# A change to a kernel

A Trainium2 kernel in raw Bass. Each change is traced through the code before it is run; then its result is given, and at the end why.

## The inputs

From the reference program:

~~~python
kernel_name = 'mk_macaron_d2_jaxref_r4_a55e92'
~~~

The reference program's inputs, by name, type and shape:

~~~text
L0_attn_x: float32 [8, 1024, 256]
L0_attn_W_qkv: float32 [256, 768]
L0_attn_W_o: float32 [256, 256]
L0_ffn_W_r: float32 [256, 256]
L0_ffn_W_k: float32 [256, 256]
L0_ffn_W_v: float32 [256, 256]
L0_ffn_mu_r: float32 [256]
L0_ffn_mu_k: float32 [256]
L1_attn_Wq: float32 [256, 256]
L1_attn_Wk: float32 [256, 256]
L1_attn_Wv: float32 [256, 256]
L1_attn_Wo: float32 [256, 256]
L1_ffn_W: float32 [256, 256]
L1_ffn_Wp: float32 [64, 256]
L1_ffn_bp: float32 [64]
L1_ffn_sim: float32 [64, 4]
L1_ffn_temp: float32 [1]
L1_ffn_Wd0: float32 [1, 256]
L1_ffn_Wu0: float32 [256, 1]
L1_ffn_Wd1: float32 [2, 256]
L1_ffn_Wu1: float32 [256, 2]
L1_ffn_Wd2: float32 [4, 256]
L1_ffn_Wu2: float32 [256, 4]
L1_ffn_Wd3: float32 [8, 256]
L1_ffn_Wu3: float32 [256, 8]
~~~

## The kernel

This version passes the check below. Parts that the changes do not touch are left out, as marked.

~~~python
import math
from contextlib import ExitStack
import numpy as np
import concourse.bass as bass
from concourse import mybir
F32 = mybir.dt.float32
F32R = mybir.dt.float32r
I32 = mybir.dt.int32
BF16 = mybir.dt.bfloat16
ALU = mybir.AluOpType
ACT = mybir.ActivationFunctionType
AX = mybir.AxisListType.X
P = 128
B, T, D = 8, 1024, 256
NB = B
H, DK = 16, 16
NT = T // P
KT = D // P
NP2 = NT // 2
CH = 512
NC = T // CH
# ... lines 22 to 48 left out
def macaron(nc, a, out):
    ctx = ExitStack()
    with ctx:
# ... lines 52 to 76 left out
        xnT = [sb(f"xnT{c}", [P, KT, PAD + CH])[:] for c in range(NC)]
# ... lines 78 to 81 left out
        ypv = sb("ypv", [P, NC, CH])
        yst = sb("yst", [P, NC, 4, G * DK])
        yrec = sb("yrec", [P, NC, G, G])
# ... lines 85 to 88 left out
        stats = sb("stats", [P, 2 * NC, 4, 6])
        mv = sb("mv", [P, 2 * NC, 4, 2])
        varep = sb("varep", [P, 2 * NC, 4])
        rstd = sb("rstd", [P, 2 * NC, 4])
# ... lines 93 to 98 left out
        arena = sb("arena", [P, 93 * KB // 2])
# ... lines 100 to 119 left out
        xns = ar(35, 4, D)
# ... lines 121 to 130 left out
        xnsq = ar(16, 4, D)
        yG = [ar(0, 4, D), ar(4, 4, D)]
        xnsG = yG
        yT1 = [ar(16, KT, CH), ar(20, KT, CH)]
        xnTG = yT1
        xt = ar(27, NC, 4, D)
# ... lines 137 to 160 left out
        with nc.allow_non_contiguous_dma(reason="small weights, once"), nc.Block() as block:
            @block.sync
            def _(sp):
                def load(dst, src):
                    sp.dma_start(dst, src).then_inc(w_in, 16)
# ... lines 166 to 170 left out
                for c in range(NC):
# ... lines 172 to 240 left out
            def _(act):
                n = 10
                def load(dst, src):
                    nonlocal n
                    act.dma_start(dst, src).then_inc(w_in, 16)
# ... lines 246 to 264 left out
            def _(dve):
# ... lines 266 to 271 left out
                nc.vector.tensor_scalar(mu[:, :, 1, :], mu[:, :, 0, :], -1.0, 1.0, ALU.mult, ALU.add).then_inc(w_dve, 1)
                nc.vector.tensor_scalar(rsim[0:PROJ, 4, 1:2], rsim[0:PROJ, 1, 0:1], math.log(1.0 / 0.01), None,
                                        ALU.min).then_inc(w_dve, 1)
                nc.vector.tensor_tensor(rsim[0:PROJ, 3], rsim[0:PROJ, 0], rsim[0:PROJ, 0], ALU.mult).then_inc(w_dve, 1)
# ... lines 276 to 294 left out
                nc.vector.scalar_tensor_tensor(out=rsim[0:PROJ, 7], in0=rsim[0:PROJ, 0], scalar=rsim[0:PROJ, 4, 0:1],
                                               in1=rsim[0:PROJ, 5], op0=ALU.mult, op1=ALU.mult).then_inc(w_dve, 1)
# ... lines 297 to 301 left out
                nc.vector.tensor_scalar(rbp[0:PROJ, :], ones[0:PROJ, :], rsim[0:PROJ, 2, 0:1], None, ALU.mult).then_inc(w_dve, 1)
# ... lines 303 to 309 left out
                for k in range(KT):
                    nc.vector.scalar_tensor_tensor(out=wk[:, k], in0=kmean[:, k].unsqueeze(2).broadcast_to([P, H, DK]),
                                                   scalar=-1.0 / DK, in1=wk[:, k], op0=ALU.mult, op1=ALU.add)
        stream_names = "ln rs xn xu es ep ea".split()
# ... lines 314 to 318 left out
        for n in stream_names:
            s[n] = [sem(f"{n}{q}") for q in range(2 * NC)]
        for n in chunk_names:
            s[n] = [sem(f"{n}{c}") for c in range(NC)]
# ... lines 323 to 325 left out
        tunits = [(c, kb, hp) for c in range(NC) for kb in range(4 * (c + 1)) for hp in range(2)]
# ... lines 327 to 361 left out
        sums_at = {SX + NTU * g + (10, NTU + 2)[c]: (g, c) for g in range(NG * NB) for c in range(NC)}
# ... lines 363 to 375 left out
        if True:
            with nc.Block() as block:
# ... lines 378 to 403 left out
                def xv(q):
                    return xnT[q][:, :, PAD:PAD + CH] if q < NC else xnTG[q - NC]
                def xq(q):
                    return x[:, 4 * q:4 * q + 4] if q < NC else xt[:, q - NC]
                def weave(core, front, tail, lag=0):
                    live = []
                    for tick in range(NTICK):
                        for b in range(NB):
                            for c in range(NC):
                                if F_AT[b][c] == tick:
                                    live.append((c, front(c, b)))
                                if G_AT[b][c] == tick:
                                    live.append((NC + c, tail(NC + c, b)))
# ... lines 417 to 420 left out
                        for q in range(2 * NC):
# ... lines 422 to 424 left out
                            if at is not None and q < NC:
                                core(at, 1 + q)
                def ln_pe(q, b, n, src):
                    yield from idle(3)
                    nc.tensor.wait_ge(s["xn"][q], 4 * norms(q, b, n) + 4)
# ... lines 430 to 436 left out
                def norms(q, b, n):
                    return 5 * b + n if q < NC else b
# ... lines 439 to 441 left out
                def ffn_pe(c, b, f):
                    yield from ln_pe(c, b, 2 * f, xns)
# ... lines 444 to 481 left out
                def lin_pe(c, b):
                    xn = xv(c)
                    yield from ln_pe(c, b, 1, xns)
                    xT_ready(nc.tensor, c, b, 1)
                    for m in range(KT):
                        bk = f_take(c, b, "q", m)
                        for k in range(KT):
                            last = mm(bk, wqkv[:, k, m * P:(m + 1) * P], xn[:, k], start=k == 0, stop=k == KT - 1)
                        last.then_inc(s["f_full"], 1)
                        yield
                    for j in range(4):
                        bk = f_take(c, b, "kv", j)
                        for k in range(KT):
                            last = mm(bk, xn[:, k, j * P:(j + 1) * P], wqkv[:, k, D:3 * D], start=k == 0, stop=k == KT - 1)
# ... lines 496 to 576 left out
                def exp_pe(q, b, n):
                    xn = xv(q)
                    e = 1 if q == 3 else 0
                    yield from ln_pe(q, b, n, xns if q < NC else xnsG[q - NC])
                    xT_ready(nc.tensor, q, b, n)
                    bk = f_take(q, b, "rt")
                    for t in range(4):
                        for k in range(KT):
                            last = mm(bk[:, t * RS:t * RS + RW], xn[:, k, t * P:(t + 1) * P], wroute[:, k], start=k == 0,
# ... lines 586 to 594 left out
                    for p in range(2):
                        bk = f_take(q, b, "up", p)
                        for i in range(2):
                            t = 2 * p + i
                            for k in range(KT):
                                mm(bk[:, i * D:(i + 1) * D], xn[:, k, t * P:(t + 1) * P], wf1[:, k], start=k == 0, stop=False)
# ... lines 601 to 604 left out
                def qkv_pe(c, b):
                    xn = xv(c)
                    yield from ln_pe(c, b, 4, xnsq)
                    xT_ready(nc.tensor, c, b, 4)
                    def heads(w, qk, m):
                        bk = f_take(c, b, "qk", qk, m)
                        for k in range(KT):
                            last = mm(bk, w[:, k, m * P:(m + 1) * P], xn[:, k], start=k == 0, stop=k == KT - 1)
# ... lines 613 to 616 left out
                    for p in range(2):
                        bk = f_take(c, b, "v1", p)
                        for i in range(2):
                            for k in range(KT):
                                last = mm(bk[:, i * D:(i + 1) * D], xn[:, k, (2 * p + i) * P:(2 * p + i + 1) * P], wv1[:, k],
# ... lines 622 to 634 left out
                def tail_pe(q, b):
                    c = q - NC
# ... lines 637 to 649 left out
                        for i in range(2):
                            for k in range(KT):
                                last = mm(bk[:, i * D:(i + 1) * D], yT1[c][:, k, (2 * p + i) * P:(2 * p + i + 1) * P], wo1[:, k],
                                          start=k == 0, stop=k == KT - 1)
                        last.then_inc(s["f_full"], 1)
                        yield
                    yield
                    yield from exp_pe(q, b, 0)
                    yield
                def score(g, i):
                    h, blocks = sunits[i]
                    b_ = slot(g, h // 2)
                    nc.tensor.wait_ge(stack_in[b_], 16 * ND * loads(g, h // 2))
                    bk = r_take("s", g, i)
                    for qb, k0, n, col in blocks:
                        last = mm(bk[:, col:col + n], stq[b_][:, h % 2, qb * P:(qb + 1) * P], stk[b_][:, h % 2, k0:k0 + n],
                                  start=True, stop=True)
                    last.then_inc(s["r_full"], 1)
                def tscore(u):
                    g, i = divmod(u, NTU)
                    c, kb, hp = tunits[i]
                    if i == 0:
                        nc.tensor.wait_ge(max_in[g % 2], 64 * (g // 2 + 1))
                    n = width(c, kb)
                    b_ = slot(g, hp)
                    for j in range(2):
                        if u >= 1:
                            nc.tensor.wait_ge(s["exp_done"], 2 * u + j - 1)
                        mm(ps(j)[:, 0:n], stk[b_][:, j, kb * P:(kb + 1) * P],
                                  stq[b_][:, j, (c + 1) * CH - n:(c + 1) * CH], start=True, stop=True).then_inc(
                                      s["t_ps"], 1)
                def values(u):
                    g, i = divmod(u, NTU)
                    c, kb, _ = tunits[i]
                    yu = NC * g + c
                    n = width(c, kb)
                    if g % NG == 0 and kb % 4 == 0:
                        nc.tensor.wait_ge(s["v_in"], 32 * (g // NG) + 16 * (kb // 4 + 1))
                    nc.tensor.wait_ge(s["exp_done"], 2 * u + 2)
                    if i in DIAG:
                        nc.tensor.wait_ge(s["causal"], len(DIAG) * g + DIAG.index(i) + 1)
                    if kb == 0 and yu >= 1:
                        nc.tensor.wait_ge(s["ypv_done"], yu)
                    for j in range(G):
                        at = VP * (G * (g % NG) + j)
                        last = mm(ps(2)[HP * j:HP * (j + 1), CH - n:CH], vsm[:, kb, at:at + HP], pexp[:, (u - 1 + j // 2) % NPX, j % 2, 0:n],
                                  start=kb == 0, stop=kb == 4 * c + 3, tile_position=(0, HP * j))
                    last.then_inc(s["pv_done"], 1)
                def core_pe(t, part):
                    u = t - SX
                    if part == 0 and 0 <= u + 1 < NU * NB:
                        tscore(u + 1)
                    if part == 1 and u % 2 == 0 and 2 <= u < NU * NB + 1:
                        values(u - 1)
                    if (t, part) in score_at:
                        score(*score_at[t, part])
                    if part == 2 and t in y_tr_at:
                        g, c = y_tr_at[t]
                        nc.tensor.wait_ge(s["ypv_done"], NC * g + c + 1)
                        bk = r_take("y", g, c)
                        for k in range(4):
                            last = nc.tensor.transpose(bk[:, k * P:(k + 1) * P], ypv[:, c, k * P:(k + 1) * P], ident[:])
                        last.then_inc(s["r_full"], 1)
                    if part == 2 and t in max_tr_at:
                        g = max_tr_at[t]
                        nc.tensor.wait_ge(s["mx_comb"], g + 1)
                        bk = r_take("m", g)
                        nc.tensor.transpose(bk[0:G * NT, 0:P], mxa[:, g % 2], ident[:]).then_inc(s["r_full"], 1)
                @block.tensor
                def _(pe):
                    weave(core_pe, front_pe, tail_pe)
                def ln_dve(q, b, n, dst, ready):
                    xs = xq(q)
                    ready()
                    for t in range(4):
                        nc.vector.bn_stats(stats[:, q, t], xs[:, t]).then_inc(s["ln"][q], 1)
                    nc.vector.wait_ge(s["ln"][q], 8 * norms(q, b, n) + 4)
                    for t in range(4):
                        nc.vector.bn_aggr(mv[:, q, t], stats[:, q, t]).then_inc(s["ln"][q], 1)
                    yield
# ... lines 730 to 736 stand in the diff
                    yield
                    yield
                def updated(q, b, n):
                    nc.vector.wait_ge(s["xu"][q], 4 * b + n)
                def ffn_dve(c, b, f):
                    def ready():
                        if f:
                            for p in range(2):
                                f_gone(nc.vector, c, b, "lo", p)
                        elif b:
                            nc.vector.wait_ge(s["xin"][c], 16 * b)
                        else:
                            nc.vector.wait_ge(w_x[c], 16)
                    yield from ln_dve(c, b, 2 * f, xns, ready)
                    yield
                    for m, (xm, name) in enumerate(((xmA, "mixk"), (xmB, "mixr"))):
                        for k in range(KT):
                            nc.vector.wait_ge(s[name][c], 4 * b + 2 * f + k + 1)
                            nc.vector.scalar_tensor_tensor(out=xm[:, :, k], in0=xv(c)[:, k].rearrange("p (h t) -> p h t", h=2),
                                                           scalar=mu[:, m, 0, k:k + 1], in1=xm[:, :, k], op0=ALU.mult,
                                                           op1=ALU.add).then_inc(s["mix"][c], 1)
                        yield
                    yield from idle(4)
                    for p in range(2):
                        f_gone(nc.vector, c, b, "r", f, p)
                        f_filled(nc.vector, c, b, "o", f, p)
                        tv = th[:, p].rearrange("p t c -> p (t c)")
                        nc.vector.scalar_tensor_tensor(out=tv, in0=tv, scalar=1.0, in1=f_bank(c, b, "o", f, p), op0=ALU.add,
                                                       op1=ALU.mult).then_inc(f_freed(c, b, "o", f, p), 1)
                        f_gone(nc.vector, c, b, "o", f, p)
                        xs = xq(c)[:, 2 * p:2 * p + 2]
                        nc.vector.scalar_tensor_tensor(out=xs, in0=th[:, p], scalar=0.25, in1=xs, op0=ALU.mult,
                                                       op1=ALU.add).then_inc(s["xu"][c], 1)
                        yield
                def rsqrt(y, v, tmp, done, count):
                    end = count + NEWTON - 1
                    def then(ins):
                        nonlocal count
                        count += 1
                        ins.then_inc(done, 1)
                        nc.vector.wait_ge(done, count)
                    then(nc.vector.tensor_scalar(tmp.bitcast(I32), v.bitcast(I32), 1, None, ALU.logical_shift_right))
                    then(nc.vector.tensor_scalar(y.bitcast(I32), tmp.bitcast(I32), -1.0, float(0x5f3759df), ALU.mult, ALU.add))
                    for _ in range(3):
                        then(nc.vector.scalar_tensor_tensor(out=tmp, in0=y, scalar=-0.5, in1=y, op0=ALU.mult, op1=ALU.mult))
                        then(nc.vector.tensor_tensor(tmp, tmp, v, ALU.mult))
                        then(nc.vector.scalar_tensor_tensor(out=y, in0=tmp, scalar=1.5, in1=y, op0=ALU.add, op1=ALU.mult))
                    assert count == end
                NEWTON = 12
                def lin_dve(c, b):
                    yield from ln_dve(c, b, 1, xns, lambda: updated(c, b, 2))
                    yield from idle(4)
                    for j in range(4):
                        nc.vector.wait_ge(s["ksq"][c], 4 * b + j + 1)
                        nc.vector.reduce_sum(kvar[:, j], ksq[:, j % 2].rearrange("p (h d) -> p h d", h=H), AX).then_inc(s["kvar"][c], 1)
                        yield
                    nc.vector.wait_ge(s["kvar"][c], 4 * b + 4)
                    kvf, krf, ktf = (v[:].rearrange("p t h -> p (t h)") for v in (kvar, krs, ktmp))
                    nc.vector.tensor_scalar(kvf, kvf, EPS, None, ALU.add).then_inc(s["newton"][c], 1)
                    nc.vector.wait_ge(s["newton"][c], NEWTON * b + 1)
                    rsqrt(krf, kvf, ktf, s["newton"][c], NEWTON * b + 1)
                    yield
                    def masked(j):
                        if c == 0 and j == 0 and b >= 3:
                            for o in range(NC):
                                nc.vector.wait_ge(s["xout"][o], 16 * (b - 2))
                        elif c == 0 and j == 0 and b:
                            nc.vector.wait_ge(s["qkout"][1], 64 * b)
                        for i in range(2):
                            f_filled(nc.vector, c, b, "sc", j, i)
                            nc.vector.tensor_tensor(scm[:, i].rearrange("p (j c) -> p j c", j=G),
                                                    f_bank(c, b, "sc", j, i).rearrange("p (j c) -> p j c", j=G),
                                                    mask01[:].unsqueeze(1).broadcast_to([P, G, P]), ALU.mult).then_inc(
                                                        f_freed(c, b, "sc", j, i), 1)
                    def state(j):
                        t = 4 * c + j
                        if t == NT - 1:
                            return
                        f_filled(nc.vector, c, b, "st", j)
                        if t >= 2:
                            nc.vector.wait_ge(s["st"], 6 * b + t - 1)
                        nc.vector.tensor_tensor(smask if t else ssb[:, 0],
                                                f_bank(c, b, "st", j)[:, 0:D].rearrange("p (k c) -> p k c", k=KT),
                                                bdmask[:].rearrange("p h d -> p (h d)").unsqueeze(1).broadcast_to([P, KT, P]),
                                                ALU.mult).then_inc(f_freed(c, b, "st", j), 1)
                    def added(p):
                        f_filled(nc.vector, c, b, "lo", p)
                        xs = xq(c)[:, 2 * p:2 * p + 2]
                        nc.vector.tensor_tensor(xs, xs, f_bank(c, b, "lo", p).rearrange("p (t c) -> p t c", t=2), ALU.add).then_inc(
# ... lines 826 to 837 left out
                def exp_dve(q, b, n, ready):
# ... lines 839 to 852 left out
                    yield from ln_dve(q, b, n, xns if q < NC else xnsG[q - NC], ready)
# ... lines 854 to 867 left out
                    then(nc.vector.tensor_tensor(row(0), row(0), over(one(1)), ALU.mult))
                    then(nc.vector.reduce_max(one(2), row(0), AX))
                    then(nc.vector.tensor_tensor(row(1), row(0), over(one(2)), ALU.subtract))
                    yield
                    then(nc.vector.tensor_scalar(row(2), row(1), 0.0, None, ALU.is_equal))
                    then(nc.vector.tensor_tensor(row(2), row(2), first[:].unsqueeze(1).broadcast_to([P, 4, NE]), ALU.mult))
# ... lines 874 to 879 left out
                    then(nc.vector.tensor_tensor(row(5), row(3), over(one(5)), ALU.mult))
                    f_gone(nc.vector, q, b, "rt")
                    r0 = 0
                    for k, r in enumerate(RANKS):
                        dv = dg[:, e, :, r0:r0 + r]
                        then(nc.vector.tensor_tensor(dv, dv, row(5)[:, :, k:k + 1].broadcast_to([P, 4, r]), ALU.mult), False)
# ... lines 886 to 888 left out
                    for p in range(2):
                        f_filled(nc.vector, q, b, "up", p)
                        xs = xq(q)[:, 2 * p:2 * p + 2]
                        nc.vector.scalar_tensor_tensor(out=xs, in0=f_bank(q, b, "up", p).rearrange("p (t c) -> p t c", t=2), scalar=0.5,
                                                       in1=xs, op0=ALU.mult, op1=ALU.add).then_inc(f_freed(q, b, "up", p), 1)
# ... lines 894 to 897 left out
                def qkv_dve(c, b):
# ... lines 899 to 901 left out
                    yield from ln_dve(c, b, 4, xnsq, ready)
                    def rope(qk, m):
# ... lines 904 to 906 left out
                        nc.vector.tensor_tensor(ra[:, m], src, ropet[:, m, cs], ALU.mult).then_inc(s["rab"][c], 1)
                        nc.vector.tensor_tensor(rb[:, 1 - m], src, ropet[:, 3 - m, cs], ALU.mult).then_inc(f_freed(c, b, "qk", qk, m), 1)
                    def low(qk):
# ... lines 910 to 914 left out
                        nc.vector.tensor_tensor(rlo.bitcast(F32R), ra, rhi, ALU.subtract).then_inc(s["rlo"][c], 1)
# ... lines 916 to 938 left out
                def tail_dve(q, b):
                    c = q - NC
                    yield from idle(7)
                    for p in range(2):
                        nc.vector.wait_ge(s["gin"][c], 32 * b + 32)
                        f_filled(nc.vector, q, b, "so", p)
                        xs = xq(q)[:, 2 * p:2 * p + 2]
                        nc.vector.tensor_tensor(xs, xs, f_bank(q, b, "so", p).rearrange("p (t c) -> p t c", t=2), ALU.add).then_inc(
# ... lines 947 to 950 left out
                def negate(g):
# ... lines 952 to 955 left out
                    nc.vector.tensor_scalar(mhi[:, g % 2], mt, -1.0, None, ALU.mult).then_inc(s["m_hl"], 1)
                    nc.vector.wait_ge(s["m_hl"], g + 1)
                    nc.vector.scalar_tensor_tensor(out=mlo[:, g % 2], in0=mt, scalar=-1.0, in1=mhi[:, g % 2].bitcast(F32),
                                                   op0=ALU.mult, op1=ALU.subtract).then_inc(s["r_used"], 1)
                def finish(g, c):
                    yu = NC * g + c
# ... lines 962 to 967 left out
                    nc.vector.tensor_tensor(yst[:, c].rearrange("p b (j d) -> p b j d", j=G), yt[:, :, :, 0:DK],
                                            yrec[:, c].unsqueeze(3).broadcast_to([P, 4, G, DK]), ALU.mult).then_inc(s["r_used"], 1)
                def core_dve(t, part):
                    if (t, part) in score_at:
# ... lines 972 to 974 left out
                        for qb, k0, n, col in blocks:
                            dst = mxa[:, g % 2, NT * h + qb:NT * h + qb + 1] if k0 == 0 else mxb[:, g % 2, 4 * h + qb - 4:4 * h + qb - 3]
                            sc = r_bank("s", g, i)[:, col:col + n]
                            if k0 + n == P * (qb + 1):
                                last = nc.vector.tensor_tensor_reduce(out=sc, in0=sc, in1=maskneg[:, CH - n:CH], scale=1.0, scalar=LOWEST,
                                                                      op0=ALU.add, op1=ALU.max, accum_out=dst)
                            else:
                                last = nc.vector.reduce_max(dst, sc, AX)
# ... lines 983 to 1040 left out
                def lin_act(c, b):
# ... lines 1042 to 1067 left out
                    def raw(j):
                        if c == 0 and j == 0 and b >= 3:
                            for o in range(NC):
# ... lines 1071 to 1090 left out
                    yield
                    yield
                def exp_act(q, b, n):
                    e = 1 if q == 3 else 0
                    yield from ln_act(q, b, n)
                    yield from idle(2)
                    nc.scalar.wait_ge(s["es"][q], 17 * b + 1)
                    nc.scalar.activation(psq[e], projb[e], ACT.Square).then_inc(s["ea"][q], 1)
                    yield
                    yield from idle(3)
                    nc.scalar.wait_ge(s["es"][q], 17 * b + 6)
                    nc.scalar.activation(wide[:, e, 4], wide[:, e, 1], ACT.Exp).then_inc(s["ea"][q], 1)
                    yield
                    yield from idle(2)
                    f_filled(nc.scalar, q, b, "dgT")
                    for t in range(4):
                        last = nc.scalar.activation(dgT[e][:, t], f_bank(q, b, "dgT")[:, 0:P], ACT.Copy, scale=tmask[:, t:t + 1])
                    last.then_inc(f_freed(q, b, "dgT"), 1)
                    yield
                    yield from idle(3)
                def qkv_act(c, b):
                    yield from ln_act(c, b, 4)
                    yield from idle(3)
                    def rows(p):
                        if p == 0:
                            nc.scalar.wait_ge(s["vone"][0], b + 1)
                            if c:
                                nc.scalar.wait_ge(s["vout"][0], 16 * b + 16)
                        f_filled(nc.scalar, c, b, "v1", p)
                        nc.scalar.copy(vst[:, 2 * p:2 * p + 2, :, 0:DK],
                                       f_bank(c, b, "v1", p).rearrange("p (t h d) -> p t h d", t=2, h=H)).then_inc(f_freed(c, b, "v1", p), 1)
                    def high(qk):
                        nc.scalar.wait_ge(s["rr"][c], 2 * b + qk + 1)
                        if qk:
                            nc.scalar.wait_ge(s["qkout"][c], 64 * b + 32)
                        elif c:
                            nc.scalar.wait_ge(s["qkout"][0], 64 * b + 64)
                        nc.scalar.copy(rhi.bitcast(F32R), ra).then_inc(s["rhi"][c], 1)
                    rows(0)
                    yield
                    rows(1)
                    high(0)
                    yield
                    yield from idle(3)
                    high(1)
                    yield
                    yield
                def front_act(c, b):
                    yield from ffn_act(c, b, 0)
                    yield from lin_act(c, b)
                    yield from ffn_act(c, b, 1)
                    yield from exp_act(c, b, 3)
                    yield from qkv_act(c, b)
                def tail_act(q, b):
                    c = q - NC
                    yield from idle(5)
                    for k in range(KT):
                        f_filled(nc.scalar, q, b, "yT", k)
                        nc.scalar.copy(yT1[c][:, k], f_bank(q, b, "yT", k)).then_inc(f_freed(q, b, "yT", k), 1)
                    yield
                    yield from idle(3)
                    yield from exp_act(q, b, 0)
                    yield
                def core_act(t, part):
                    u = t - SX
                    if part == 0 and 0 <= u < NU * NB:
                        g, i = divmod(u, NTU)
                        c, kb, hp = tunits[i]
                        n = width(c, kb)
                        if u >= NPX:
                            nc.scalar.wait_ge(s["pv_done"], (u - NPX) // 2 + 1)
                        for j in range(2):
                            nc.scalar.wait_ge(s["t_ps"], 2 * u + j + 1)
                            nc.scalar.activation(pexp[:, u % NPX, j, 0:n], ps(j)[:, 0:n], ACT.Exp, scale=DK ** -0.5).then_inc(s["exp_done"], 1)
                    if part == 0 and t in sums_at:
                        g, c = sums_at[t]
                        nc.scalar.wait_ge(s["pv_done"], (NTU * g + (8 if c == 0 else NTU)) // 2)
                        if g:
                            nc.scalar.wait_ge(s["r_full"], rtab["y", g - 1, c] + 1)
                        nc.scalar.copy(ypv[:, c], ps(2)).then_inc(s["ypv_done"], 1)
# ... lines 1171 to 1186 stand in the diff
                    if c:
                        nc.gpsimd.wait_ge(s["carry"], 2 * b + f + 1)
                    for k in range(KT):
                        nc.gpsimd.tensor_scalar(xmB[:, :, k], xnT[c][:, k, PAD - 1:PAD - 1 + CH].rearrange("p (h t) -> p h t", h=2),
                                                mu[:, 1, 1, k:k + 1], zcol[:], ALU.mult, ALU.add).then_inc(s["mixr"][c], 1)
# ... lines 1192 to 1198 stand in the diff
                    def spread_heads(j):
                        if c == 0 and j == 0 and b >= 3:
                            f_filled(nc.gpsimd, 3, b - 3, "up", 1)
                        if j == 0:
                            for m in range(KT):
                                f_gone(nc.gpsimd, c, b, "q", m)
                        if j >= 2:
                            f_filled(nc.gpsimd, c, b, "sc", j - 2, 3)
                        for o in range(2):
                            nc.gpsimd.tensor_scalar(qbd[:, j % 2, :, o], qT[:, :, j * P:(j + 1) * P], pmask[:, o:o + 1], zcol[:],
                                                    ALU.mult, ALU.add).then_inc(s["qbd"][c], 1)
                    def scaled(j):
                        if j == 0:
                            nc.gpsimd.wait_ge(s["newton"][c], NEWTON * b + NEWTON)
                        f_gone(nc.gpsimd, c, b, "kv", j)
                        v = vlin[:, j].rearrange("p q (s d) -> p q s d", d=DK)[:, :, 0:3:2]
                        nc.gpsimd.tensor_tensor(v, v, krs[:, j].rearrange("p (q s) -> p q s", s=2).unsqueeze(3).broadcast_to([P, H // 2, 2, DK]),
                                                ALU.mult).then_inc(s["vs"][c], 1)
                    def select(j):
                        for i in (2, 3):
                            f_gone(nc.gpsimd, c, b, "sc", j, i)
                            v = scm[:, i].rearrange("p (j c) -> p j c", j=G)
                            nc.gpsimd.affine_select(out=v, in_=v, compare_op=ALU.is_ge, fill=0.0, base=0, pattern=[[0, G], [1, P]],
                                                    channel_multiplier=-1).then_inc(s["sel"][c], 1)
                    def state(j):
                        t = 4 * c + j
                        if t == 0 or t == NT - 1:
                            return
                        f_gone(nc.gpsimd, c, b, "st", j)
                        if t >= 2:
                            nc.gpsimd.wait_ge(s["st"], 6 * b + t - 1)
                            f_filled(nc.gpsimd, (t - 1) // 4, b, "y", (t - 1) % 4)
                        else:
                            f_gone(nc.gpsimd, 0, b, "st", 0)
                        nc.gpsimd.tensor_tensor(ssb[:, t % 2], ssb[:, (t - 1) % 2], smask, ALU.add).then_inc(s["st"], 1)
                    spread_heads(0)
                    yield
                    spread_heads(1)
                    yield
                    for j in range(4):
                        if j == 0:
                            for i in range(4):
                                scaled(i)
                        if j in (1, 2):
                            spread_heads(j + 1)
                        yield
                        yield
                        select(j)
                        state(j)
                        yield
# ... lines 1249 to 1255 stand in the diff
                    nc.gpsimd.wait_ge(s["ep"][q], 2 * b + 1)
                    nc.gpsimd.tensor_tensor(narrow[:, e, 1], narrow[:, e, 0], mhalf[:], ALU.pow).then_inc(s["ep"][q], 1)
# ... lines 1258 to 1264 stand in the diff
                        nc.gpsimd.memset(vst[:, :, :, DK:VP], 1.0).then_inc(s["vone"][0], 1)
                    yield
                    yield
                    def add(qk):
                        nc.gpsimd.wait_ge(s["rab"][c], 4 * b + 2 * qk + 2)
                        for m in range(KT):
                            f_gone(nc.gpsimd, c, b, "qk", qk, m)
                        nc.gpsimd.tensor_tensor(ra, ra, rb, ALU.add).then_inc(s["rr"][c], 1)
                    add(0)
                    yield
                    yield from idle(3)
                    add(1)
                    yield
                    yield from idle(2)
                def front_pool(c, b):
                    yield from ffn_pool(c, b, 0)
                    yield from lin_pool(c, b)
                    yield from ffn_pool(c, b, 1)
                    yield from exp_pool(c, b, 3)
                    yield from qkv_pool(c, b)
                def tail_pool(q, b):
                    yield from idle(9)
                    yield from exp_pool(q, b, 0)
                    yield
                def core_pool(t, part):
                    u = t - SX - 1
                    if part == 0 and 0 <= u < NU * NB and u % NTU in DIAG:
                        nc.gpsimd.wait_ge(s["exp_done"], 2 * u + 2)
                        v = pexp[:, u % NPX, :, 0:P]
                        nc.gpsimd.affine_select(out=v, in_=v, compare_op=ALU.is_ge, fill=0.0, base=0, pattern=[[0, 2], [1, P]],
                                                channel_multiplier=-1).then_inc(s["causal"], 1)
                @block.gpsimd
                def _(pool):
                    weave(core_pool, front_pool, tail_pool)
                def batch_rows(dram, b):
                    return dram[b * 4 * P:(b + 1) * 4 * P]
                def stack_load(g, hp):
                    b, h = g // NG, G * (g % NG) + 2 * hp
                    b_ = slot(g, hp)
                    nc.sync.dma_start(stq[b_][MROW:SROWS].bitcast(F32).rearrange("p h t -> p (h t)"), zero_d).then_inc(stack_in[b_], 16)
                    qr, kr = (batch_rows(d, b).rearrange("(x h) t -> x (h t)", h=H)[:, T * h:T * (h + 2)] for d in (q_d, k_d))
                    for st, r, src in ((stq[b_], 0, qr[0:2 * DK]), (stk[b_], 0, kr[0:2 * DK]), (stq[b_], 2, qr[0:2 * DK]),
                                       (stk[b_], 2, kr[DK:2 * DK]), (stk[b_], 3, kr[0:DK])):
                        nc.sync.dma_start(st[DK * r:DK * r + src.shape[0]].bitcast(F32).rearrange("p h t -> p (h t)"), src).then_inc(
                            stack_in[b_], 16)
                load_at = {}
                for n in range(2 * NG * NB):
                    at = SX - LEAD + n * NTU // 2 - 4
                    if n >= NSLOT:
                        at = max(at, SX + NTU * ((n - NSLOT) // 2 + 1))
                    load_at.setdefault(at, []).append(divmod(n, 2))
                def core_sp(t, part):
                    sp = nc.sync
                    if part:
                        return
                    if t - 1 in max_tr_at:
                        g = max_tr_at[t - 1]
                        sp.wait_ge(s["r_used"], rtab["m", g] + 1)
                        for hp in range(2):
                            for i, m in enumerate((mhi, mlo)):
                                sp.dma_start(stq[slot(g, hp)][MROW + i:MROW + i + 1].bitcast(F32).rearrange("o h t -> o (h t)"),
                                             m[2 * NT * hp:2 * NT * (hp + 1), g % 2].bitcast(F32)).then_inc(max_in[g % 2], 16)
                    if t - 1 in y_tr_at:
                        g, c = y_tr_at[t - 1]
                        b, h = g // NG, G * (g % NG)
                        sp.wait_ge(s["r_used"], rtab["y", g, c] + 1)
                        sp.dma_start(tokens(y_d, b, c)[:, :, DK * h:DK * (h + G)], yst[:, c]).then_inc(s["y_out"][c], 16)
                    for g, hp in load_at.get(t, ()):
                        n = 2 * g + hp
                        b = g // NG
                        for o in range(NC):
                            sp.wait_ge(s["qkout"][o], 64 * b + 64)
                        if n >= NSLOT:
                            old = (n - NSLOT) // 2
                            sp.wait_ge(s["t_ps"], 2 * NTU * (old + 1))
                            sp.wait_ge(max_in[old % 2], 64 * (old // 2 + 1))
                        stack_load(g, hp)
                    for b in range(NB):
                        for k, at in enumerate((SX + NU * b - 7, SX + NU * b + 3)):
                            if t == at:
                                for o in range(NC):
# ... lines 1346 to 1349 left out
                def front_sp(c, b):
# ... lines 1351 to 1364 left out
                    if b + 1 < NB:
                        sp.wait_ge(s["xn"][c], 20 * b + 20)
# ... lines 1367 to 1382 left out
                def tail_sp(q, b):
                    c = q - NC
                    sp = nc.sync
                    for o in range(NC):
# ... lines 1387 to 1389 left out
                    if b:
                        for o in range(NC):
# ... lines 1392 to 1400 left out
                def _(sp):
                    weave(core_sp, front_sp, tail_sp)
                    for c in range(NC):
# ... lines 1404 to 1420 left out
~~~

## The check

Each version is built for the chip and then run in the instruction-level simulator with its race detector on. The run must end, and the outputs must be finite and agree with the reference within bounds. A version can fail by a data race, a semaphore race, a deadlock, NaN or inf, wrong values, a read of memory that it has not written, or a refusal by the build. The simulator fills memory that was never written with NaN and refuses most reads of bytes that still belong to an earlier tile.

## Change 1, to the kernel above

~~~diff
--- before.py
+++ after.py
@@ -730,7 +730,7 @@
                     yield
                     nc.vector.wait_ge(s["ln"][q], 8 * norms(q, b, n) + 8)
                     nc.vector.wait_ge(s["rs"][q], 2 * norms(q, b, n) + 2)
-                    for t in range(4):
+                    for t in range(2):
                         nc.vector.tensor_scalar(dst[:, t], xs[:, t], mv[:, q, t, 0:1], rstd[:, q, t:t + 1], ALU.subtract,
                                                 ALU.mult).then_inc(s["xn"][q], 1)
                     yield
@@ -1171,16 +1171,22 @@
                 @block.scalar
                 def _(act):
                     weave(core_act, front_act, tail_act)
-                def ln_pool(q, b, n):
+                def ln_pool(q, b, n, dst):
+                    xs = xq(q)
                     yield
                     nc.gpsimd.wait_ge(s["ln"][q], 8 * norms(q, b, n) + 8)
                     nc.gpsimd.tensor_scalar(varep[:, q], mv[:, q, :, 1], EPS, None, ALU.add).then_inc(s["rs"][q], 1)
                     nc.gpsimd.wait_ge(s["rs"][q], 2 * norms(q, b, n) + 1)
                     nc.gpsimd.tensor_tensor(rstd[:, q], varep[:, q], mhalf[:], ALU.pow).then_inc(s["rs"][q], 1)
                     yield
+                    nc.gpsimd.wait_ge(s["rs"][q], 2 * norms(q, b, n) + 2)
+                    nc.gpsimd.wait_ge(s["xn"][q], 4 * norms(q, b, n) + 1)
+                    for t in (2, 3):
+                        nc.gpsimd.tensor_scalar(dst[:, t], xs[:, t], mv[:, q, t, 0:1], rstd[:, q, t:t + 1], ALU.subtract,
+                                                ALU.mult).then_inc(s["xn"][q], 1)
                     yield from idle(3)
                 def ffn_pool(c, b, f):
-                    yield from ln_pool(c, b, 2 * f)
+                    yield from ln_pool(c, b, 2 * f, xns)
                     xT_ready(nc.gpsimd, c, b, 2 * f)
                     if b and f == 0 and c == 0:
                         nc.gpsimd.wait_ge(s["vout"][1], 16 * b)
@@ -1192,7 +1198,7 @@
                     yield
                     yield from idle(8)
                 def lin_pool(c, b):
-                    yield from ln_pool(c, b, 1)
+                    yield from ln_pool(c, b, 1, xns)
                     if c == 0:
                         nc.gpsimd.memset(vlin[:, :, :, DK:2 * DK], 0.0).then_inc(s["lz"], 1)
                     yield from idle(7)
@@ -1249,7 +1255,7 @@
                     yield from idle(4)
                 def exp_pool(q, b, n):
                     e = 1 if q == 3 else 0
-                    yield from ln_pool(q, b, n)
+                    yield from ln_pool(q, b, n, xns if q < NC else xnsG[q - NC])
                     yield from idle(4)
                     nc.gpsimd.wait_ge(s["es"][q], 17 * b + 3)
                     nc.gpsimd.tensor_scalar(narrow[:, e, 0], narrow[:, e, 0], 1e-24, None, ALU.max).then_inc(s["ep"][q], 1)
@@ -1258,7 +1264,7 @@
                     yield
                     yield from idle(8)
                 def qkv_pool(c, b):
-                    yield from ln_pool(c, b, 4)
+                    yield from ln_pool(c, b, 4, xnsq)
                     yield
                     if c == 0:
                         nc.gpsimd.wait_ge(s["xu"][1], 4 * b + 4)
~~~

### Trace

1. The diff by hunk.
 - Hunk at 730, `ln_dve`: the normalising loop goes from `range(4)` to `range(2)`. It touches `dst[:, 0:2]`, and VectorE now gives 2 increments of `s["xn"][q]` per norm.
 - Hunk at 1171, `ln_pool`: it gains `dst` and `xs = xq(q)`, waits on `rs` at 2N+2 and on `xn` at 4N+1 (N = `norms(q, b, n)`), and two `tensor_scalar` for t = 2, 3, each incrementing `xn`.
 - `ffn_pool` and `lin_pool` pass `xns`; `exp_pool` passes `xns` or `xnsG[q - NC]`; `qkv_pool` passes `xnsq`.

2. Destinations. VectorE uses `ln_dve(c, b, 2 * f, xns, ready)`, `ln_dve(c, b, 1, xns, ...)`, `xns if q < NC else xnsG[q - NC]`, and `xnsq` for n = 4. The Pool arguments match all four, as do PE's (`ln_pe(c, b, 4, xnsq)` and the rest). Slices 0, 1 come from VectorE and 2, 3 from Pool, so all four are written under the names that PE reads.

3. Counts on `xn`. First norm, q=0, b=0, n=0: N=0, VectorE adds 2, Pool adds 2, and PE waits for 4. Middle, b=3, n=2: N=17, so the count runs from 68 to 72, and PE waits for 72. Last, b=7, n=4: N=39, PE waits for 160 = 40 × 4. Tail streams have N=b; at b=7 the total is 32 and PE waits for 32. `front_sp` waits for 20b+20, which is five norms of 4. Every printed full-count wait keeps its value.

4. Can Pool's wait for 4N+1 be met by the wrong increment? Pool's own two increments for norm N follow the wait in its program, so only VectorE can raise 4N to 4N+1. Could VectorE's norm N start while Pool's increments of norm N-1 are outstanding? For n=1, VectorE passes `updated(c, b, 2)`, which needs `xu` increments made after `f_filled(... "o", f, p)`. PE produces "o" only after `ln_pe` passes the preceding full count. For n=2 the `lo` additions come before, and `lin_pe` starts with the full-count wait. For n=3 and n=4 the updates behind them are likewise PE results of the previous norm. Across batches, VectorE waits for `xin[c]` at 16b; a full wait for 20b+20 is printed in `front_sp` under `if b + 1 < NB`, but the DMA line is left out. Independently, qkv's rope work on VectorE consumes PE output behind its full wait. The 4N base is therefore reached before VectorE starts norm N.

5. Is the PE wait for 4N+4 ambiguous now that two engines increment? Four increments exist for the norm and all four are required, in whatever order they land. Increments of the next norm need PE results from behind this wait, by step 4. No subset can meet it.

6. Reads by the new Pool instructions. `mv[:, q, t, 0:1]` is written by `bn_aggr`; Pool has waited for `ln` at 8N+8, all four aggregations. `rstd[:, q]` is written by Pool's `pow`, which increments `rs` to 2N+2. The Trainium skill's GPSIMD Engine Reference states that consecutive Pool instructions are no barrier between cores, and asks for a semaphore wait where another core's partitions are read. Here each core reads its own partitions, and the added wait for 2N+2 orders the pair as well. `xs[:, 2:4]` was already complete when VectorE's `bn_stats` read it after `ready()`, and `ln` at 8N+8 carries that to Pool.

7. Overwriting `dst`. `xns` is one buffer shared by both chunks and several norms; who tells Pool that PE has finished the previous transposes? Pool has no direct wait on PE. It waits for 4N+1, which is the completion of VectorE's write to `dst[:, 0]` for this same norm. Every wait VectorE made before that write is therefore inherited, `ready()` included. VectorE's earlier accesses to aliased arena bytes are covered too: the skill's PSUM page describes the VectorE queue as strict FIFO, and the increment sits on completion of a later instruction. The same holds for `xnsq` over `ar(16, ...)` and `xnsG` over `yG`. Some `ready` bodies are left out, but the previous VectorE loop wrote slices 2 and 3 after those same waits, with no wait between its four writes. Protection for the whole destination therefore had to precede t=0, so the new wait for the first increment suffices.

8. Overwriting what Pool reads. The next VectorE write of `x` in `ffn_dve` follows `f_filled(... "o" ...)`; `added` follows "lo"; expert updates follow "up". All are PE results behind 4N+4, which includes both Pool completions. Input reload is behind `sp.wait_ge(s["xn"][c], 20 * b + 20)`. `mv` is rewritten by the next norm's `bn_aggr`, behind the same chain. `varep` and `rstd` are rewritten by Pool after its next `ln` wait, which is later again. Arena bytes of `dst` get a new owner only after PE has read them, and PE waited for both writers.

9. Cycle check. In `ln_dve` the normalisation stands after two yields, slot 2. In `ln_pool`, `rstd` is at slot 1 and the new code at slot 2, before `idle(3)`. PE waits at slot 3. Pool slot 2 needs VectorE slot 2, which needs Pool slot 1. For the tail, Pool starts its norm after `idle(9)`; VectorE has `idle(7)` plus two passes, whose yields are in left-out lines. Even if VectorE were in a later slot, it needs only Pool's slot-1 `rs` increments, already issued.

10. Could VectorE, before reaching its slot 2, need Pool work now queued behind the new wait? `weave` visits streams in the same list order on each engine, with core parts between. VectorE work standing earlier depends on Pool work in earlier positions: causal masks are issued by Pool in part 0 while PE's `values` is in part 1. For the unit u-1 both stand in the same tick, with Pool first. The mix products come at Pool's slot 5, after slot 2, and VectorE's use of them follows its own normalisation. VectorE's `weave` call is left out, so its `lag` cannot be seen; the printed stream order shows no back edge. No added yield shifts later Pool stages.

11. Legality. Both inputs and outputs are SBUF, so Pool's lack of PSUM access is not touched. The instruction takes two `[P, 1]` pointer scalars; passing Pool code has `mu[:, 1, 1, k:k + 1], zcol[:]` in the same form. `stats`-side scalars are allocated by `sb` alongside the others and `xs[:, t]` is a `[P, 256]` row like the output. `ALU.subtract` followed by `ALU.mult` is ordinary arithmetic. The skill does not list Pool's permitted operations one by one. Space is unchanged.

12. Values. Each element still gets (x − mean) · rstd. The skill says the ordinary elementwise path on GPSIMD computes in fp32, so at most rounding differs.

13. Weighing. The riskiest access is Pool's write to `xns[:, 2:4]`, shared across streams. It is closed by `nc.gpsimd.wait_ge(s["xn"][q], 4 * norms(q, b, n) + 1)`, which borrows VectorE's ordering, while PE's full-count wait closes the reading side. Residual doubt rests on waits for `xn` in left-out lines and on the hidden VectorE `weave` call. The forecast is that the version passes.

Verdict before the run: it passes the check (chance of passing: 87 in 100).

### Result

The version passed the check. It also gave the right result on a Trainium2 chip.

## Why change 1 passed

A near version failed with a data race:

~~~text
RaceCondition: Single-core race (core 0)
WRITE(arena) without proper synchronization with prior op READ(arena) which is PE instruction #77, but this WRITE is only synchronized with PE instructions through #74.
Prior Instruction I-320 :  PE Matmult out=[dt.float32@bank3_set+768:[[1024, 128], [1, 128]]] in=[dt.float32@ident_set:[[128, 128], [1, 128]], dt.float32@arena_set+9472:[[11904, 128], [1, 128]]] start_tensor_calc=True stop_tensor_calc=True is_transpose=True tile_size=(128, 128) tile_position=(0, 0) 
[cut]
~~~

From that version to this one:

~~~diff
--- before.py
+++ after.py
@@ -1181,4 +1181,5 @@
                     yield
                     nc.gpsimd.wait_ge(s["rs"][q], 2 * norms(q, b, n) + 2)
+                    nc.gpsimd.wait_ge(s["xn"][q], 4 * norms(q, b, n) + 1)
                     for t in (2, 3):
                         nc.gpsimd.tensor_scalar(dst[:, t], xs[:, t], mv[:, q, t, 0:1], rstd[:, q, t:t + 1], ALU.subtract,
~~~

The weak place is the Pool write to `xns[:, 2:4]`, because both chunks and several norms reuse `xns`. Pool's `ln` and `rs` waits cover `mv` and `rstd`; they do not cover PE's earlier transposes out of `xns`.

The line that keeps it right is `nc.gpsimd.wait_ge(s["xn"][q], 4 * norms(q, b, n) + 1)`. Only VectorE can take the count from 4N to 4N+1, by completing its write of `dst[:, 0]` for the same norm. Pool thus inherits every wait VectorE had passed by then. VectorE had earlier written all four slices with no wait between them, so its ordering against old readers already had to stand before slice 0.

The near version differs only by lacking this line. Its message names a WRITE(arena) against PE #77, ordered only through #74. That read starts at arena element 9472. With 11904 elements for `93 * KB // 2`, KB is 256 elements, so `xns = ar(35, 4, D)` likely starts at 8960, and 9472 is then `xns[:, 2]`, Pool's first new slice. The printed part of the message does not name the writer; it is likely the added Pool `tensor_scalar`. The rule, from the message: a write must be ordered after the prior read. The order itself comes from the code.

The trace in hindsight. The forecast was right. Step 7 decided it: Pool has no direct wait on PE in `ln_pool` and borrows VectorE's order through the wait for 4N+1. The near run confirms that this wait is needed.



Recounted: 68 to 72 for b=3, n=2; 160 for N=39; 32 for the tail at b=7.

Step 7 rested partly on left-out `ready` bodies, step 8 on unseen arena owners, and steps 9 and 10 on the left-out VectorE `weave` call and part of `weave`. The pass settles the deadlock doubt and the operand doubt of step 11 for the build and simulator. The separate chip run gave the right result.

To carry over. When part of a write to a shared buffer moves to another engine, check that the new writer is ordered after the buffer's old readers as well as after its own inputs; a wait on the old writer's first write of the same round can carry that order if the old writer needed no further wait for the moved slices.
